# A change to a kernel

A Trainium2 kernel in raw Bass. Each change is traced through the code before it is run; then its result is given, and at the end why.

## The inputs

The reference program's inputs, by name, type and shape:

~~~text
x: float32 [2500, 512]
src: int32 [40000]
dst: int32 [40000]
edge_type_10: int32 [40000]
edge_weight: float32 [40000]
L0_gnn_Wq: float32 [2, 512, 512]
L0_gnn_bq: float32 [2, 512]
L0_gnn_Wk: float32 [2, 512, 512]
L0_gnn_bk: float32 [2, 512]
L0_gnn_Wv: float32 [2, 512, 512]
L0_gnn_bv: float32 [2, 512]
L0_gnn_Ws: float32 [2, 512, 512]
L0_gnn_bs: float32 [2, 512]
L0_gnn_W1: float32 [512, 1024]
L0_gnn_b1: float32 [1024]
L0_gnn_W2: float32 [1024, 512]
L0_gnn_b2: float32 [512]
L0_gnn_ln_g: float32 [512]
L0_gnn_ln_b: float32 [512]
~~~

## The kernel

This version passes the check below. Parts that the changes do not touch are left out, as marked.

~~~python
import concourse.bass as bass
from concourse import mybir
from contextlib import ExitStack
F32 = mybir.dt.float32
F32R = mybir.dt.float32r
BF16 = mybir.dt.bfloat16
I32 = mybir.dt.int32
ALU = mybir.AluOpType
ACT = mybir.ActivationFunctionType
AX = mybir.AxisListType
P = 128
NODES, EDGES, C, HEADS, LAYERS = 2500, 40000, 512, 8, 2
HID = 2 * C
D = C // HEADS
KC = C // P
FC = HID // P
BLOCKS = -(-NODES // P)
ROWS = BLOCKS * P
TPS = 2
SE = TPS * P
EDGE_ROWS = -(-EDGES // SE)
STEPS = EDGE_ROWS + BLOCKS - 1
# ... lines 23 to 26 left out
CT = TILES // CHUNKS
SLOTS = CT * P
HALF = 8
# ... lines 30 to 36 stand in the diff
BIG = 1e30
PAD_DST = 1 << 20
EPS = 1e-5
assert STEPS % BODY == 0 and TILES % CHUNKS == 0 and STEPS + HALF <= TABLE
class Shared:
    pass
class Phase:
    def __init__(self, nc, stack, tag):
        self.nc, self.stack, self.tag, self.sems = nc, stack, tag, []
    def sb(self, name, shape, dt=F32):
        return self.stack.enter_context(self.nc.sbuf_tensor(f"{self.tag}_{name}", shape, dt))
    def ps(self, name, shape):
        return self.stack.enter_context(self.nc.psum_tensor(f"{self.tag}_{name}", shape, F32))
    def sem(self, name):
        self.sems.append(self.nc.alloc_semaphore(f"{self.tag}_{name}"))
        return self.sems[-1]
    def give_back(self):
        self.nc.clear_and_free_semaphores(self.sems)
        self.nc.all_engine_barrier()
# ... lines 56 to 62 left out
def build_constants(nc, k):
    with ExitStack() as stack:
        ph = Phase(nc, stack, "const")
        row_i = ph.sb("row_i", [P, P], I32)
        col_i = ph.sb("col_i", [P, 1], I32)
        iotas_done, steps = ph.sem("iotas_done"), ph.sem("steps")
        with nc.Block() as block:
            @block.gpsimd
            def _(pool):
                nc.gpsimd.iota(row_i[:], pattern=[[1, P]], base=0, channel_multiplier=0).then_inc(iotas_done, 1)
                nc.gpsimd.iota(col_i[:], pattern=[[0, 1]], base=0, channel_multiplier=1).then_inc(iotas_done, 1)
            @block.vector
            def _(dve):
                link = chain(dve, steps)
                nc.vector.memset(k.ones[:], 1.0)
                nc.vector.memset(k.eps[:], EPS)
                dve.wait_ge(iotas_done, 2)
                nc.vector.tensor_copy(k.iota_row[:], row_i[:])
                link(nc.vector.tensor_copy(k.iota_col[:], col_i[:]))
                link(nc.vector.tensor_scalar(k.ident[:], k.iota_row[:], k.iota_col[:, 0:1], None, ALU.is_equal))
def build_step_tables(nc, k):
    with ExitStack() as stack:
        ph = Phase(nc, stack, "tab")
        cols = EDGE_ROWS * SE // P
# ... lines 87 to 123 left out
        big = ph.ps("big", [P, 6 * 512])
        small = ph.ps("small", [P, 512])
        ends = ph.ps("ends", [P, 512])
        dst_in, bound_in, steps = ph.sem("dst_in"), ph.sem("bound_in"), ph.sem("steps")
        counted, summed = ph.sem("counted"), ph.sem("summed")
# ... lines 129 to 136 left out
        with nc.Block() as block:
            @block.sync
            def _(sp):
                sp.dma_start(dst_i[:], k.dst.rearrange("(p c) -> p c", p=P)).then_inc(dst_in, 16)
                sp.wait_ge(local_known, 1)
                for g in range(STEP_GROUPS):
                    sp.dma_start(k.local_d[g * P * SE:(g + 1) * P * SE].rearrange("(p e) -> p e", p=P),
                                 local16[:, g, :]).then_inc(local_out, 16)
                sp.wait_ge(local_out, 16 * STEP_GROUPS)
            @block.gpsimd
            def _(pool):
                nc.gpsimd.iota(bound_i[:], pattern=[[P, BLOCKS + 1]], base=0,
                               channel_multiplier=0).then_inc(bound_in, 1)
                pool.wait_ge(rows_known, 1)
                for g in range(STEP_GROUPS):
                    at = bass.IndirectOffsetOnAxis(ap=row_i[:, g:g + 1], axis=0)
                    nc.gpsimd.indirect_dma_start(src_i[:, g, :], None, k.src, at).then_inc(src_in, 16)
                    nc.gpsimd.indirect_dma_start(sdst_i[:, g, :], None,
                                                 k.dst.rearrange("(r e) -> r e", e=SE), at).then_inc(sdst_in, 16)
# ... lines 156 to 242 left out
            def _(pe):
# ... lines 244 to 250 left out
                for which, table in enumerate((src_f, local, key)):
                    for g in range(STEP_GROUPS):
                        for t in range(TPS):
                            last = nc.tensor.transpose(pair(which, g, t), table[:, g, t * P:(t + 1) * P], k.ident[:])
                last.then_inc(turned, 1)
                pe.wait_ge(keys_ready, 1)
                for g in range(CT):
                    last = nc.tensor.transpose(big[:, g * P:(g + 1) * P],
# ... lines 259 to 265 left out
def split_product(nc, out, a_hi, a_lo, b_hi, b_lo, chunks):
    n = 3 * len(chunks)
    i = 0
    for c in chunks:
        for a, b in ((a_hi, b_hi), (a_hi, b_lo), (a_lo, b_hi)):
            last = nc.tensor.matmul(out, a(c), b(c), start=i == 0, stop=i == n - 1)
            i += 1
    return last
# ... lines 274 to 292 stand in the diff
        enc_in = [ph.sem("enc_in0"), ph.sem("enc_in1")]
        skip_in = [ph.sem("skip_in0"), ph.sem("skip_in1")] if layer else None
# ... lines 295 to 308 stand in the diff
                    if layer:
                        pe.wait_ge(x_ready, b + 1)
                    else:
                        pe.wait_ge(enc_in[u], 16 * (it + 1))
                    pe.wait_ge(lo_ready, b + 1)
                    for c in range(KC):
# ... lines 315 to 330 stand in the diff
                with pe.Fori(1, BLOCKS // 2 - 1) as it:
                    for u in range(2):
                        products(2 * it + u, u, it, False, True)
                products(BLOCKS - 2, 0, BLOCKS // 2 - 1, False, True)
                products(BLOCKS - 1, 1, BLOCKS // 2 - 1, False, False)
            @block.scalar
            def _(act):
                def load(b, u):
# ... lines 339 to 352 stand in the diff
                    act.wait_ge(raw_in[i], 16)
                    nc.scalar.activation(w[i][0][:], raw[:, i], ACT.Copy).then_inc(w_hi, 1)
                    if i == 0:
                        high_part(0, 0)
                high_part(1, 1)
                with act.Fori(1, BLOCKS // 2) as it:
                    for u in range(2):
                        load(2 * it + u, u)
                        high_part(2 * it + u, u)
            @block.vector
            def _(dve):
# ... lines 364 to 372 stand in the diff
                                            ALU.subtract).then_inc(w_lo, 1)
                def assemble(b, u, it):
                    sums = k.work[:, bass.ds(b * AGG, C)]
                    total = k.work[:, bass.ds(b * AGG + C, HEADS)]
                    nc.vector.tensor_scalar(inv[:, u, :], total, 1e-16, None, ALU.add).then_inc(steps, 1)
                    dve.wait_ge(steps, 3 * b + 1)
                    nc.vector.reciprocal(inv[:, u, :], inv[:, u, :]).then_inc(steps, 1)
                    dve.wait_ge(steps, 3 * b + 2)
                    nc.vector.tensor_tensor(x[:, u, :].rearrange("p (h d) -> p h d", h=HEADS),
                                            sums.rearrange("p (h d) -> p h d", h=HEADS),
                                            inv[:, u, :].unsqueeze(2).to_broadcast([P, HEADS, D]), ALU.mult).then_inc(steps, 1)
                    dve.wait_ge(steps, 3 * b + 3)
                    dve.wait_ge(skip_in[u], 16 * (it + 1))
                    nc.vector.tensor_tensor(x[:, u, :], x[:, u, :], skip[:, u, :], ALU.add).then_inc(x_ready, 1)
                    dve.wait_ge(x_ready, b + 1)
# ... lines 388 to 436 stand in the diff
    nc.gpsimd.tensor_copy(index[:, 0, :], sources[:, 0:n]).then_inc(index_ready, 1)
    with pool.Fori(0, STEPS // BODY) as it:
        for q in range(2):
            half = 2 * it + q
            pool.wait_ge(index_ready, half + 1)
            for s in range(HALF):
                for used in rows_used:
                    pool.wait_ge(used, HALF * half + s + 1)
                pool.sem_inc(asked, 1)
                if s == HALF - 1:
                    nc.gpsimd.tensor_copy(index[:, 1 - q, :], sources[:, bass.ds((half + 1) * n, n)]).then_inc(index_ready, 1)
                for t in range(TPS):
                    at = bass.IndirectOffsetOnAxis(ap=index[:, q, s * TPS + t:s * TPS + t + 1], axis=0)
                    nc.gpsimd.indirect_dma_start(rows[:, s, t, :], None, table, at).then_inc(k.rows_in[s], 16)
def score(nc, k, layer):
    with ExitStack() as stack:
        ph = Phase(nc, stack, f"score{layer}")
        rows = ph.sb("rows", [P, RING, TPS, C])
        index = ph.sb("index", [P, 2, HALF * TPS], I32)
# ... lines 456 to 469 stand in the diff
                gather_rows(nc, k, pool, k.k_d, rows, index, index_ready, asked, [multiplied])
            @block.sync
            def _(sp):
                def load(first, q):
# ... lines 474 to 490 stand in the diff
                            pe.wait_ge(multiplied, n + RING - 1)
                            for t in range(TPS):
                                e = (s * TPS + t) * P
# ... lines 494 to 499 stand in the diff
                    dve.wait_ge(local_in[q], 16 * times)
                    if half_done is not None:
                        dve.wait_ge(q_ready, half_done)
                    nc.vector.tensor_scalar(hot[:, q, :], local[:, q, :], k.iota_col[:, 0:1], None,
                                            ALU.is_equal).then_inc(hot_ready, 1)
                def multiply(n, s, times):
                    dve.wait_ge(k.rows_in[s % RING], 16 * TPS * (gathered_before + times))
                    dve.wait_ge(q_ready, n + HALF + 1)
                    dve.wait_ge(act_summed, n + 1)
                    dve.wait_ge(dve_summed, n + 1)
                    nc.vector.tensor_tensor(prod[:, s % PRODS], q_ps[s % 2][:], rows[:, s % RING], ALU.mult
                                            ).then_inc(multiplied, 1)
                def add_up(n, s):
                    dve.wait_ge(multiplied, n + RING + 1)
                    nc.vector.tensor_reduce(
# ... lines 515 to 537 stand in the diff
                        for t in range(TPS):
                            for h in range(DVE_HEADS1, HEADS):
                                at = prod[:, s % PRODS, t, h * D:(h + 1) * D]
                                last = nc.scalar.activation(
                                    at, at, ACT.Copy,
                                    accum_out=k.edge[:, bass.ds(n * TPS + t, 1), h:h + 1].rearrange("p a b -> p (a b)"))
                        last.then_inc(act_summed, 1)
def soften_collect(nc, k, layer):
    with ExitStack() as stack:
        ph = Phase(nc, stack, f"coll{layer}")
# ... lines 548 to 550 left out
        carry = [ph.sb(f"carry{i}", [1, HEADS, CHUNKS]) for i in range(2)]
        carry_ch = [ph.sb(f"carry_ch{i}", [1, CHUNKS, HEADS]) for i in range(2)]
        carry_col = ph.sb("carry_col", [P, 2])
# ... lines 554 to 563 stand in the diff
        carry_ready, carry_turned = ph.sem("carry_ready"), ph.sem("carry_turned")
        less_max, raised, back, steps = ph.sem("less_max"), ph.sem("raised"), ph.sem("back"), ph.sem("steps")
        e_known, cleared = ph.sem("e_known"), ph.sem("cleared")
        gathered_before = (2 * layer + 1) * STEPS // RING
        index_ready = ph.sem("index_ready")
# ... lines 569 to 574 stand in the diff
        flip = lambda x: x[:, ::-1]
        QUART = 4
        QUARTS = -(-CT // QUART)
        with nc.Block() as block:
            @block.gpsimd
# ... lines 580 to 585 stand in the diff
                for g in range(CT):
                    last = nc.tensor.transpose(big[:, g * P:(g + 1) * P], fwd[:, g * P:(g + 1) * P], k.ident[:])
                last.then_inc(turned, 1)
                pe.wait_ge(ends_ready, 1)
                nc.tensor.matmul(small[0:1, 0:P], fwd[:, SLOTS - 1:SLOTS], k.ident[:], start=True, stop=True)
                nc.tensor.matmul(small[0:1, P:2 * P], bwd[:, 0:1], k.ident[:], start=True, stop=True).then_inc(ends_turned, 1)
                pe.wait_ge(carry_ready, 1)
                for i in range(2):
                    last = nc.tensor.matmul(cols[:, i:i + 1], carry_ch[i][:].rearrange("p c h -> p (c h)"),
                                            k.ones[0:1, 0:1], start=True, stop=True)
                last.then_inc(carry_turned, 1)
                pe.wait_ge(raised, 1)
                for g in range(CT):
# ... lines 599 to 605 stand in the diff
                            pe.wait_ge(hot_ready, BODY // HOT_STEPS * it + s // HOT_STEPS + 1)
                        pe.wait_ge(ev_dve, n + RING + 1)
                        pe.wait_ge(ev_act, n + RING + 1)
                        pe.wait_ge(added, n + 1)
                        for t in range(TPS):
# ... lines 611 to 621 stand in the diff
                scan = lambda out, flags, data, first: v.tensor_tensor_scan(out, flags, data, first, ALU.add, ALU.max)
                before, after = k.fresh[:, 0:SLOTS], k.fresh[:, 1:SLOTS + 1]
# ... lines 624 to 628 left out
                scan(flip(bwd), flip(after), flip(big[:, 0:SLOTS]), -BIG).then_inc(ends_ready, 1)
# ... lines 630 to 652 left out
                def one_hot(pair, slot, free):
                    if free is not None:
                        dve.wait_ge(summed, free)
                    n = HOT_STEPS * TPS
                    nc.vector.tensor_tensor(hot[:, slot], k.iota_row[:].unsqueeze(1).to_broadcast([P, n, P]),
                                            local_flat[:, bass.ds(pair * n, n)].unsqueeze(2).to_broadcast([P, n, P]),
                                            ALU.is_equal).then_inc(hot_ready, 1)
                def weigh(n, s, times):
                    dve.wait_ge(k.rows_in[s % RING], 16 * TPS * (gathered_before + times))
# ... lines 662 to 683 stand in the diff
                    for s in range(BODY):
                        n = BODY * it + s
                        if not (last and s >= BODY - 2):
                            weigh(n + 2, (s + 2) % BODY, BODY // RING * it + (s + 2) // RING + 1)
# ... lines 688 to 700 stand in the diff
                    if n % 2 == 1:
                        m = min(QUART, CT - g)
                        act.wait_ge(back, n + 1)
                        nc.scalar.activation(scores[:, g:g + m],
                                             big[:, g * P:(g + m) * P].rearrange("p (g c h) -> p g c h", g=m, h=HEADS),
                                             ACT.Copy).then_inc(e_known, 1)
                act.wait_ge(e_known, QUARTS)
                with act.Fori(0, STEPS // BODY) as it:
# ... lines 709 to 720 stand in the diff
    GB = 4
    GROUPS = BLOCKS // GB
    GN = GB * P
    ZS = 4
    with ExitStack() as stack:
        ph = Phase(nc, stack, "mlp")
        w1 = [ph.sb(f"w1{part}", [P, KC, HID], F32R) for part in ("hi", "lo")]
        w2 = [ph.sb(f"w2{part}", [P, FC, C], F32R) for part in ("hi", "lo")]
        gain, shift, b2 = (ph.sb(n, [P, C]) for n in ("gain", "shift", "b2"))
        b1 = ph.sb("b1", [P, FC])
        skip = ph.sb("skip", [P, GB, C])
        enc = ph.sb("enc", [P, GB, C])
# ... lines 733 to 743 left out
        PIECES = 4
        with ExitStack() as early:
            raw_t = early.enter_context(nc.sbuf_tensor("mlp_raw", [P, PIECES, KC, C], F32))
        h_hi = ph.sb("h_hi", [P, FC, GN], F32R)
        h_lo = ph.sb("h_lo", [P, FC, GN], F32R)
        raw = [raw_t[:, i] for i in range(PIECES)]
        w1_v = k.W1.rearrange("(c p) n -> p c n", p=P)
        w2_v = k.W2.rearrange("(c p) n -> p c n", p=P)
        source = [w1_v[:, :, i * C:(i + 1) * C] for i in range(2)] + [w2_v[:, i * KC:(i + 1) * KC, :] for i in range(2)]
# ... lines 753 to 755 left out
        raw_in = [ph.sem(f"raw_in{i}") for i in range(PIECES)]
        w_hi, w1_lo, w2_lo = ph.sem("w_hi"), ph.sem("w1_lo"), ph.sem("w2_lo")
        skip_in, skip_free = ph.sem("skip_in"), ph.sem("skip_free")
        enc_in, enc_ready, enc_free = ph.sem("enc_in"), ph.sem("enc_ready"), ph.sem("enc_free")
        steps, var_known, std_known = ph.sem("steps"), ph.sem("var_known"), ph.sem("std_known")
# ... lines 761 to 764 left out
        stored = [ph.sem(f"stored{i}") for i in range(ZS)]
        with nc.Block() as block:
            @block.sync
            def _(sp):
# ... lines 769 to 775 stand in the diff
                        sp.wait_ge(enc_free, g)
                    rows = k.x[g * GN:(g + 1) * GN, :]
                    sp.dma_start(enc[:], rows.rearrange("(i p) c -> p i c", p=P)).then_inc(enc_in, 16)
                def store(b):
                    sp.wait_ge(out_ready, b + 1)
                    rows = min(P, NODES - b * P)
                    sp.dma_start(k.out[b * P:b * P + rows, :], z[0:rows, b % ZS, :]).then_inc(stored[b % ZS], 16)
                load_skip(0)
                for i in range(PIECES):
                    sp.dma_start(raw[i], source[i]).then_inc(raw_in[i], 16)
                with nc.allow_non_contiguous_dma(reason="a few hundred elements"):
                    sp.dma_start(b1[:], k.b1.rearrange("(c p) -> p c", p=P)).then_inc(b1_in, 16)
# ... lines 788 to 803 left out
            def _(pool):
# ... lines 805 to 842 left out
                def weight_low(i):
                    dve.wait_ge(w_hi, i + 1)
                    v.tensor_tensor(split[i][1], raw[i], split[i][0].bitcast(F32), ALU.subtract).then_inc(w1_lo, 1)
# ... lines 846 to 991 left out
            def _(pe):
                def turn(g, i):
                    b = GB * g + i
                    pe.wait_ge(y_ready, b + 1)
                    if b >= 2:
                        pe.wait_ge(y_lo, b - 1)
                    for c in range(KC):
                        last = nc.tensor.transpose(yt_ps[i % 2][:, c * P:(c + 1) * P],
                                                   y[:, g % 2, i, c * P:(c + 1) * P], k.ident[:])
                    last.then_inc(turned, 1)
# ... lines 1002 to 1012 left out
                def result(g, i):
# ... lines 1014 to 1017 left out
                    for f in range(FC):
# ... lines 1019 to 1022 left out
                        for n, (a, w) in enumerate(((h_hi, w2[0]), (h_hi, w2[1]), (h_lo, w2[0]))):
                            last = nc.tensor.matmul(z_ps[i % 2][:], a[:, f, at], w[:, f, :],
# ... lines 1025 to 1028 left out
                for g in range(GROUPS):
                    hidden(g)
                    for i in range(GB):
                        result(g, i)
                        if g + 1 < GROUPS and i in (1, 2):
                            turn(g + 1, 2 * i - 2)
                            turn(g + 1, 2 * i - 1)
def graph_attention(nc, x, src, dst, Wq, bq, Wk, bk, Wv, bv, Ws, bs, W1, b1, W2, b2, ln_g, ln_b, out):
    k = Shared()
# ... lines 1038 to 1044 stand in the diff
        k.ident, k.iota_row, k.ones = (ph.sb(n, [P, P]) for n in ("ident", "iota_row", "ones"))
        k.iota_col, k.eps = ph.sb("iota_col", [P, 1]), ph.sb("eps", [P, 1])
        k.work = ph.sb("work", [P, BLOCKS * AGG])
# ... lines 1048 to 1061 left out
                    k.edge = Phase(nc, edges, f"layer{layer}").sb("edge", [P, TILES, HEADS])
# ... lines 1063 to 1086 left out
~~~

## The check

Each version is built for the chip and then run in the instruction-level simulator with its race detector on. The run must end, and the outputs must be finite and agree with the reference within bounds. A version can fail by a data race, a semaphore race, a deadlock, NaN or inf, wrong values, a read of memory that it has not written, or a refusal by the build. The simulator fills memory that was never written with NaN and refuses most reads of bytes that still belong to an earlier tile.

## Change 1, to the kernel above

~~~diff
--- before.py
+++ after.py
@@ -30,7 +30,8 @@
 BODY = 2 * HALF
 RING = HALF
 PRODS = 4
-SUMS = 4
+EVS, SUMS = 4, 2
+SIDE_STEPS = [3, 4, 5, 6]
 HOT_STEPS, HOTS = 2, 4
 AGG = C + HEADS
 DVE_HEADS1, DVE_HEADS2 = 4, 5
@@ -274,19 +275,19 @@
 def project(nc, k, layer):
     with ExitStack() as stack:
         ph = Phase(nc, stack, f"proj{layer}")
-        OUTS = 4
+        OUTS = 2
         raw = ph.sb("raw", [P, OUTS, KC, C])
         w = [[ph.sb(f"w{i}{part}", [P, KC, C], F32R) for part in ("hi", "lo")] for i in range(OUTS)]
-        bias = ph.sb("bias", [P, OUTS, C])
+        bias = ph.sb("bias", [P, OUTS + 1, C])
         x = ph.sb("x", [P, 2, C])
         enc = ph.sb("enc", [P, 2, C]) if layer else x
         skip = ph.sb("skip", [P, 2, C]) if layer else None
         inv = ph.sb("inv", [P, 2, HEADS]) if layer else None
-        xt_hi = ph.sb("xt_hi", [P, 2, KC, P], F32R)
-        xt_lo = ph.sb("xt_lo", [P, 2, KC, P], F32R)
-        staged = ph.sb("staged", [P, 2, 3, C])
+        xt = ph.sb("xt", [P, 2, 2, KC, P], F32R)
+        k_out = ph.sb("k_out", [P, 2, C])
+        base = ph.sb("base", [P, 2, C])
         xt_ps = [ph.ps(f"xt_ps{i}", [P, C]) for i in range(2)]
-        out_ps = [ph.ps(f"out_ps{i}", [P, C]) for i in range(OUTS)]
+        out_ps = [[ph.ps(f"out_ps{u}{i}", [P, C]) for i in range(OUTS)] for u in range(2)]
         raw_in = [ph.sem(f"raw_in{i}") for i in range(OUTS)]
         w_hi, w_lo = ph.sem("w_hi"), ph.sem("w_lo")
         bias_in = ph.sem("bias_in")
@@ -295,14 +296,32 @@
         enc_free, skip_free = ph.sem("enc_free"), ph.sem("skip_free")
         x_ready, turned = ph.sem("x_ready"), ph.sem("turned")
         hi_ready, lo_ready, product = ph.sem("hi_ready"), ph.sem("lo_ready"), ph.sem("product")
-        out_done, steps, stage_free = ph.sem("out_done"), ph.sem("steps"), ph.sem("stage_free")
+        out_done, steps, stored_count = ph.sem("out_done"), ph.sem("steps"), ph.sem("stored_count")
         stored = [ph.sem("stored0"), ph.sem("stored1")]
-        node_rows = lambda b: bass.ds(b * P, P)
+        base_out = [ph.sem("base_out0"), ph.sem("base_out1")]
+        flat_xt = lambda u, part: xt[:, u, part].rearrange("p c n -> p (c n)")
         with nc.Block() as block:
             @block.gpsimd
             def _(pool):
-                for i, b in enumerate((k.bk, k.bv, k.bs, k.bq)):
+                for i, b in enumerate((k.bk, k.bq, k.bs)):
                     pool.dma_start(bias[:, i, :], b[layer].partition_broadcast(P)).then_inc(bias_in, 16)
+                pool.wait_ge(bias_in, 16 * (OUTS + 1))
+                def skip_base(b, u, it, first):
+                    if not first:
+                        pool.wait_ge(base_out[u], 16 * it)
+                    pool.wait_ge(enc_in[u], 16 * (it + 1))
+                    nc.gpsimd.tensor_tensor(base[:, u, :], enc[:, u, :], bias[:, OUTS, :], ALU.add).then_inc(enc_free, 1)
+                    pool.wait_ge(enc_free, b + 3)
+                    pool.sem_inc(stored_base, 1)
+                    pool.dma_start(k.skip_d[layer][bass.ds(b * P, P), :], base[:, u, :]).then_inc(base_out[u], 16)
+                stored_base = ph.sem("stored_base")
+                for u in range(2):
+                    skip_base(u, u, 0, True)
+                with pool.Fori(1, BLOCKS // 2) as it:
+                    for u in range(2):
+                        skip_base(2 * it + u, u, it, False)
+                for u in range(2):
+                    pool.wait_ge(base_out[u], 16 * (BLOCKS // 2))
             @block.tensor
             def _(pe):
                 def turn(b, u, it):
@@ -315,16 +334,16 @@
                         last = nc.tensor.transpose(xt_ps[u][:, c * P:(c + 1) * P], x[:, u, c * P:(c + 1) * P], k.ident[:])
                     last.then_inc(turned, 1)
                 def products(b, u, it, first, ahead):
+                    if ahead:
+                        turn(b + 1, 1 - u, it + u)
                     pe.wait_ge(lo_ready, b + 3)
                     for i in range(OUTS):
                         if first:
                             pe.wait_ge(w_lo, i + 1)
                         pe.wait_ge(out_done, OUTS * b + i + 1)
-                        split_product(nc, out_ps[i][:], lambda c: xt_hi[:, u, c, :], lambda c: xt_lo[:, u, c, :],
+                        split_product(nc, out_ps[u][i][:], lambda c: xt[:, u, 0, c, :], lambda c: xt[:, u, 1, c, :],
                                       lambda c: w[i][0][:, c, :], lambda c: w[i][1][:, c, :],
                                       range(KC)).then_inc(product, 1)
-                        if i == 1 and ahead:
-                            turn(b + 1, 1 - u, it + u)
                 turn(0, 0, 0)
                 products(0, 0, 0, True, True)
                 products(1, 1, 0, False, True)
@@ -339,14 +358,14 @@
                     first = act.snap(b * P)
                     if layer:
                         act.wait_ge(skip_free, b + 1)
-                        act.dma_start(skip[:, u, :], k.skip_d[bass.ds(first, P), :]).then_inc(skip_in[u], 16)
+                        act.dma_start(skip[:, u, :], k.skip_d[layer - 1][bass.ds(first, P), :]).then_inc(skip_in[u], 16)
                     act.wait_ge(enc_free, b + 1)
                     act.dma_start(enc[:, u, :], k.x[bass.ds(first, P), :]).then_inc(enc_in[u], 16)
                 def high_part(b, u):
                     act.wait_ge(turned, b + 1)
                     act.wait_ge(product, OUTS * b + OUTS)
-                    nc.scalar.activation(xt_hi[:, u].rearrange("p c n -> p (c n)"), xt_ps[u][:],
-                                         ACT.Copy).then_inc(hi_ready, 1)
+                    act.wait_ge(stored_count, b + 1)
+                    nc.scalar.activation(flat_xt(u, 0), xt_ps[u][:], ACT.Copy).then_inc(hi_ready, 1)
                 load(0, 0)
                 load(1, 1)
                 for i in range(OUTS):
@@ -364,9 +383,9 @@
                 dve.sem_inc(enc_free, 2)
                 dve.sem_inc(skip_free, 2)
                 dve.sem_inc(lo_ready, 2)
-                dve.sem_inc(out_done, OUTS)
+                dve.sem_inc(out_done, 2 * OUTS)
                 dve.sem_inc(product, 2 * OUTS)
-                dve.sem_inc(stage_free, 2)
+                dve.sem_inc(stored_count, 2)
                 def weight_low(i):
                     dve.wait_ge(w_hi, i + 1)
                     nc.vector.tensor_tensor(w[i][1][:], raw[:, i], w[i][0][:].bitcast(F32),
@@ -388,49 +407,62 @@
                     dve.sem_inc(skip_free, 1)
                 def low_part(b, u):
                     dve.wait_ge(hi_ready, b + 1)
-                    nc.vector.tensor_tensor(xt_lo[:, u].rearrange("p c n -> p (c n)"), xt_ps[u][:],
-                                            xt_hi[:, u].rearrange("p c n -> p (c n)").bitcast(F32),
+                    nc.vector.tensor_tensor(flat_xt(u, 1), xt_ps[u][:], flat_xt(u, 0).bitcast(F32),
                                             ALU.subtract).then_inc(lo_ready, 1)
-                def outputs(b, u, it, ahead):
-                    dve.wait_ge(stage_free, b + 1)
-                    for i in range(3):
-                        dve.wait_ge(product, OUTS * (b + 2) + i + 1)
-                        nc.vector.tensor_tensor(staged[:, u, i, :], out_ps[i][:], bias[:, i, :], ALU.add).then_inc(out_done, 1)
-                        if i == 0 and ahead and layer:
-                            assemble(b + 1, 1 - u, it + u)
-                        if i == 1 and ahead:
-                            low_part(b + 1, 1 - u)
-                    dve.wait_ge(out_done, OUTS * (b + 1) + 3)
-                    dve.wait_ge(enc_in[u], 16 * (it + 1))
-                    nc.vector.tensor_tensor(staged[:, u, 2, :], staged[:, u, 2, :], enc[:, u, :], ALU.add).then_inc(enc_free, 1)
-                    dve.wait_ge(product, OUTS * (b + 2) + 4)
-                    nc.vector.tensor_tensor(k.work[:, bass.ds(b * C, C)], out_ps[3][:], bias[:, 3, :],
+                def outputs(b, u, it, ahead, beyond):
+                    if beyond and layer:
+                        assemble(b + 2, u, it + 1)
+                    if ahead:
+                        low_part(b + 1, 1 - u)
+                    dve.wait_ge(stored_count, b + 1)
+                    dve.wait_ge(product, OUTS * (b + 2) + 1)
+                    nc.vector.tensor_tensor(k_out[:, u, :], out_ps[u][0][:], bias[:, 0, :], ALU.add).then_inc(out_done, 1)
+                    dve.wait_ge(product, OUTS * (b + 2) + 2)
+                    nc.vector.tensor_tensor(k.work[:, bass.ds(b * C, C)], out_ps[u][1][:], bias[:, 1, :],
                                             ALU.add).then_inc(out_done, 1)
                 weight_low(0)
                 if layer:
                     assemble(0, 0, 0)
                 low_part(0, 0)
-                for i in range(1, OUTS):
-                    weight_low(i)
-                dve.wait_ge(bias_in, 16 * OUTS)
+                weight_low(1)
+                if layer:
+                    assemble(1, 1, 0)
+                dve.wait_ge(bias_in, 16 * (OUTS + 1))
                 with dve.Fori(0, BLOCKS // 2 - 1) as it:
                     for u in range(2):
-                        outputs(2 * it + u, u, it, True)
-                outputs(BLOCKS - 2, 0, BLOCKS // 2 - 1, True)
-                outputs(BLOCKS - 1, 1, BLOCKS // 2 - 1, False)
+                        outputs(2 * it + u, u, it, True, True)
+                outputs(BLOCKS - 2, 0, BLOCKS // 2 - 1, True, False)
+                outputs(BLOCKS - 1, 1, BLOCKS // 2 - 1, False, False)
             @block.sync
             def _(sp):
-                for i, m in enumerate((k.Wk, k.Wv, k.Ws, k.Wq)):
+                for i, m in enumerate((k.Wk, k.Wq)):
                     sp.dma_start(raw[:, i], m[layer].rearrange("(c p) n -> p c n", p=P)).then_inc(raw_in[i], 16)
                 with sp.Fori(0, BLOCKS // 2) as it:
                     for u in range(2):
                         b = 2 * it + u
                         first = sp.snap(b * P)
-                        sp.wait_ge(out_done, OUTS * (b + 2))
-                        for i, table in enumerate((k.k_d, k.v_d, k.skip_d)):
-                            sp.dma_start(table[bass.ds(first, P), :], staged[:, u, i, :]).then_inc(stored[u], 16)
-                        sp.wait_ge(stored[u], 48 * (it + 1))
-                        sp.sem_inc(stage_free, 1)
+                        sp.wait_ge(lo_ready, b + 3)
+                        sp.dma_start(k.xt_d[bass.ds(first, P), :], xt[:, u].rearrange("p a c n -> p (a c n)").bitcast(F32)
+                                     ).then_inc(stored[u], 16)
+                        sp.wait_ge(out_done, OUTS * (b + 3))
+                        sp.dma_start(k.k_d[bass.ds(first, P), :], k_out[:, u, :]).then_inc(stored[u], 16)
+                        sp.wait_ge(stored[u], 32 * (it + 1))
+                        sp.sem_inc(stored_count, 1)
+        ph.give_back()
+def load_split(nc, sp, act, dve, source, raw, parts, raw_in, hi_done, lo_done):
+    if sp is not None:
+        sp.dma_start(raw[:], source.rearrange("(c p) n -> p c n", p=P)).then_inc(raw_in, 16)
+    if act is not None:
+        act.wait_ge(raw_in, 16)
+        nc.scalar.activation(parts[0][:], raw[:], ACT.Copy).then_inc(hi_done, 1)
+    if dve is not None:
+        dve.wait_ge(hi_done, 1)
+        nc.vector.tensor_tensor(parts[1][:], raw[:], parts[0][:].bitcast(F32), ALU.subtract).then_inc(lo_done, 1)
+def side_product(nc, out, xt, w, c, done):
+    for n, (a, b) in enumerate(((0, 0), (0, 1), (1, 0))):
+        last = nc.tensor.matmul(out, xt[:, a, c, :], w[b][:, c, :], start=c == 0 and n == 0, stop=c == KC - 1 and n == 2)
+    if c == KC - 1:
+        last.then_inc(done, 1)
 def gather_rows(nc, k, pool, table, rows, index, index_ready, asked, rows_used):
     sources = k.src_t[:].rearrange("p s t -> p (s t)")
     n = HALF * TPS
@@ -456,14 +488,24 @@
         local = ph.sb("local", [P, 2, HALF * SE], BF16)
         hot = ph.sb("hot", [P, 2, HALF * SE])
         prod = ph.sb("prod", [P, PRODS, TPS, C])
+        raw = ph.sb("raw", [P, KC, C])
+        w = [ph.sb(f"w{part}", [P, KC, C], F32R) for part in ("hi", "lo")]
+        bias = ph.sb("bias", [P, C])
+        xt = ph.sb("xt", [P, 2, KC, P], F32R)
+        v_out = ph.sb("v_out", [P, C])
         q_ps = [ph.ps(f"q_ps{i}", [P, TPS, C]) for i in range(2)]
+        v_ps = ph.ps("v_ps", [P, C])
+        gathered_before = 2 * layer * STEPS // RING
         index_ready = ph.sem("index_ready")
         asked = ph.sem("asked")
-        gathered_before = 2 * layer * STEPS // RING
         local_in = [ph.sem("local_in0"), ph.sem("local_in1")]
         hot_ready, q_ready = ph.sem("hot_ready"), ph.sem("q_ready")
         multiplied, act_summed, dve_summed = ph.sem("multiplied"), ph.sem("act_summed"), ph.sem("dve_summed")
+        raw_in, w_hi, w_lo, bias_in = ph.sem("raw_in"), ph.sem("w_hi"), ph.sem("w_lo"), ph.sem("bias_in")
+        xt_in, v_product, v_done, v_stored = ph.sem("xt_in"), ph.sem("v_product"), ph.sem("v_done"), ph.sem("v_stored")
         half_edges = HALF * SE
+        LOOPS = STEPS // BODY
+        assert 2 * (LOOPS - 1) == BLOCKS
         with nc.Block() as block:
             @block.gpsimd
             def _(pool):
@@ -474,17 +516,30 @@
                     sp.dma_start(local[:, q, :], k.local_d[bass.ds(first, half_edges)].partition_broadcast(P)
                                  ).then_inc(local_in[q], 16)
                 load(0, 0)
-                with sp.Fori(0, STEPS // BODY) as it:
+                load_split(nc, sp, None, None, k.Wv[layer], raw, w, raw_in, w_hi, w_lo)
+                sp.dma_start(bias[:], k.bv[layer].partition_broadcast(P)).then_inc(bias_in, 16)
+                def body(it, with_v):
                     for q in range(2):
-                        first = sp.snap((2 * it + q + 1) * half_edges)
-                        sp.wait_ge(hot_ready, 2 * it + q + 1)
+                        half = 2 * it + q
+                        first = sp.snap((half + 1) * half_edges)
+                        node = sp.snap(half * P)
+                        sp.wait_ge(hot_ready, half + 1)
                         load(first, 1 - q)
+                        if with_v:
+                            sp.dma_start(xt[:].rearrange("p a c n -> p (a c n)").bitcast(F32), k.xt_d[bass.ds(node, P), :]).then_inc(xt_in, 16)
+                            sp.wait_ge(v_done, half + 1)
+                            sp.dma_start(k.v_d[bass.ds(node, P), :], v_out[:]).then_inc(v_stored, 16)
+                with sp.Fori(0, LOOPS - 1) as it:
+                    body(it, True)
+                body(LOOPS - 1, False)
+                sp.wait_ge(v_stored, 16 * (BLOCKS + 1))
             @block.tensor
             def _(pe):
                 pe.sem_inc(q_ready, HALF)
-                with pe.Fori(0, STEPS // BODY) as it:
+                def body(it, with_v):
                     for q in range(2):
-                        pe.wait_ge(hot_ready, 2 * it + q + 2)
+                        half = 2 * it + q
+                        pe.wait_ge(hot_ready, half + 2)
                         for s in range(HALF):
                             n = BODY * it + HALF * q + s
                             node_block = pe.value_load(k.block_row[0:1, bass.ds(n, 1)], min_val=0, max_val=BLOCKS - 1)
@@ -494,6 +549,16 @@
                                 last = nc.tensor.matmul(q_ps[s % 2][:, t, :], hot[:, q, e:e + P],
                                                         k.work[:, bass.ds(node_block * C, C)], start=True, stop=True)
                             last.then_inc(q_ready, 1)
+                            if with_v and s in SIDE_STEPS:
+                                c = SIDE_STEPS.index(s)
+                                if c == 0:
+                                    pe.wait_ge(xt_in, 16 * (half + 1))
+                                    pe.wait_ge(v_done, half + 1)
+                                side_product(nc, v_ps[:], xt, w, c, v_product)
+                pe.wait_ge(w_lo, 1)
+                with pe.Fori(0, LOOPS - 1) as it:
+                    body(it, True)
+                body(LOOPS - 1, False)
             @block.vector
             def _(dve):
                 def one_hot(half_done, q, times):
@@ -515,23 +580,38 @@
                         k.edge[:, bass.ds(n * TPS, TPS), 0:DVE_HEADS1],
                         prod[:, s % PRODS, :, 0:DVE_HEADS1 * D].rearrange("p t (h d) -> p t h d", d=D), AX.X, ALU.add
                     ).then_inc(dve_summed, 1)
+                def take_v(half):
+                    dve.wait_ge(v_product, half + 1)
+                    dve.wait_ge(v_stored, 16 * (half + 1))
+                    nc.vector.tensor_tensor(v_out[:], v_ps[:], bias[:], ALU.add).then_inc(v_done, 1)
                 dve.sem_inc(multiplied, RING)
                 dve.sem_inc(dve_summed, PRODS)
                 dve.sem_inc(hot_ready, 1)
+                dve.sem_inc(v_stored, 16)
                 one_hot(None, 0, 1)
-                with dve.Fori(0, STEPS // BODY) as it:
+                load_split(nc, None, None, dve, k.Wv[layer], raw, w, raw_in, w_hi, w_lo)
+                dve.wait_ge(bias_in, 16)
+                def body(it, with_v):
                     for q in range(2):
+                        half = 2 * it + q
                         n = BODY * it + HALF * q
-                        multiply(n, 0, 2 * it + q + 1)
-                        one_hot(HALF * (2 * it + q) + HALF, 1 - q, it + q + 1)
-                        for s in range(1, HALF):
-                            multiply(n + s, s, 2 * it + q + 1)
-                            add_up(n + s - 1, s - 1)
+                        for s in range(HALF):
+                            multiply(n + s, s, half + 1)
+                            if s > 0:
+                                add_up(n + s - 1, s - 1)
+                            if s == HALF // 2:
+                                one_hot(HALF * half + HALF, 1 - q, it + q + 1)
+                        if with_v:
+                            take_v(half)
                         add_up(n + HALF - 1, HALF - 1)
+                with dve.Fori(0, LOOPS - 1) as it:
+                    body(it, True)
+                body(LOOPS - 1, False)
             @block.scalar
             def _(act):
                 act.sem_inc(act_summed, PRODS)
-                with act.Fori(0, STEPS // BODY) as it:
+                load_split(nc, None, act, None, k.Wv[layer], raw, w, raw_in, w_hi, w_lo)
+                with act.Fori(0, LOOPS) as it:
                     for s in range(BODY):
                         n = BODY * it + s
                         act.wait_ge(multiplied, n + RING + 1)
@@ -554,10 +634,15 @@
         rows = ph.sb("rows", [P, RING, TPS, C])
         index = ph.sb("index", [P, 2, HALF * TPS], I32)
         hot = ph.sb("hot", [P, HOTS, HOT_STEPS * TPS, P])
-        ev = ph.sb("ev", [P, SUMS, TPS, AGG])
+        ev = ph.sb("ev", [P, EVS, TPS, AGG])
+        raw = ph.sb("raw", [P, KC, C])
+        w = [ph.sb(f"w{part}", [P, KC, C], F32R) for part in ("hi", "lo")]
+        xt = ph.sb("xt", [P, 2, KC, P], F32R)
+        skip = ph.sb("skip", [P, 2, C])
         banks = ph.ps("banks", [P, 8, 512])
         flat_banks = banks[:].rearrange("p b n -> p (b n)")
-        big, small, cols = flat_banks[:, 0:6 * 512], banks[:, 6, :], banks[:, 7, :]
+        big, small, cols = flat_banks[:, 0:6 * 512], banks[:, 6, 0:2 * P], banks[:, 6, 2 * P:2 * P + 2]
+        skip_ps = banks[:, 7, :]
         sums = [banks[:, 2 * i:2 * i + 2, 0:AGG // 2] for i in range(SUMS)]
         sorted_out, turned = ph.sem("sorted_out"), ph.sem("turned")
         ends_ready, ends_turned = ph.sem("ends_ready"), ph.sem("ends_turned")
@@ -569,6 +654,12 @@
         asked = ph.sem("asked")
         hot_ready, ev_dve, ev_act = ph.sem("hot_ready"), ph.sem("ev_dve"), ph.sem("ev_act")
         summed, added = ph.sem("summed"), ph.sem("added")
+        raw_in, w_hi, w_lo = ph.sem("raw_in"), ph.sem("w_hi"), ph.sem("w_lo")
+        xt_in, skip_product, skip_done = ph.sem("xt_in"), ph.sem("skip_product"), ph.sem("skip_done")
+        base_in = [ph.sem("base_in0"), ph.sem("base_in1")]
+        skip_stored = [ph.sem("skip_stored0"), ph.sem("skip_stored1")]
+        LOOPS = STEPS // BODY
+        assert 2 * (LOOPS - 1) == BLOCKS
         scores = k.edge[:].rearrange("p (c g) h -> p g c h", g=CT)
         local_flat = k.local_t[:].rearrange("p s t -> p (s t)")
         flat = lambda x: x[:].rearrange("p h c -> p (h c)")
@@ -580,6 +671,22 @@
             def _(pool):
                 nc.gpsimd.memset(k.work[:], 0.0).then_inc(cleared, 1)
                 gather_rows(nc, k, pool, k.v_d, rows, index, index_ready, asked, [ev_dve, ev_act])
+            @block.sync
+            def _(sp):
+                load_split(nc, sp, None, None, k.Ws[layer], raw, w, raw_in, w_hi, w_lo)
+                for u in range(2):
+                    sp.sem_inc(skip_stored[u], 16)
+                with sp.Fori(0, LOOPS - 1) as it:
+                    for u in range(2):
+                        b = 2 * it + u
+                        first = sp.snap(b * P)
+                        sp.wait_ge(skip_stored[u], 16 * (it + 1))
+                        sp.dma_start(skip[:, u, :], k.skip_d[layer][bass.ds(first, P), :]).then_inc(base_in[u], 16)
+                        sp.dma_start(xt[:].rearrange("p a c n -> p (a c n)").bitcast(F32), k.xt_d[bass.ds(first, P), :]).then_inc(xt_in, 16)
+                        sp.wait_ge(skip_done, b + 2)
+                        sp.dma_start(k.skip_d[layer][bass.ds(first, P), :], skip[:, u, :]).then_inc(skip_stored[u], 16)
+                for u in range(2):
+                    sp.wait_ge(skip_stored[u], 16 * (BLOCKS // 2 + 1))
             @block.tensor
             def _(pe):
                 pe.wait_ge(sorted_out, 1)
@@ -599,7 +706,7 @@
                     last = nc.tensor.transpose(big[:, g * P:(g + 1) * P], bwd[:, g * P:(g + 1) * P], k.ident[:])
                     if g % QUART == QUART - 1 or g == CT - 1:
                         last.then_inc(back, 1)
-                with pe.Fori(0, STEPS // BODY) as it:
+                def body(it, with_skip):
                     for s in range(BODY):
                         n = BODY * it + s
                         if s % HOT_STEPS == 0:
@@ -611,11 +718,23 @@
                             m = hot[:, s // HOT_STEPS % HOTS, (s % HOT_STEPS) * TPS + t, :]
                             for part in range(2):
                                 last = nc.tensor.matmul(sums[s % SUMS][:, part, :], m,
-                                                        ev[:, s % SUMS, t, part * AGG // 2:(part + 1) * AGG // 2],
+                                                        ev[:, s % EVS, t, part * AGG // 2:(part + 1) * AGG // 2],
                                                         start=t == 0, stop=t == TPS - 1)
                         last.then_inc(summed, 1)
+                        if with_skip and s % HALF in SIDE_STEPS:
+                            half = 2 * it + s // HALF
+                            c = SIDE_STEPS.index(s % HALF)
+                            if c == 0:
+                                pe.wait_ge(xt_in, 16 * (half + 1))
+                                pe.wait_ge(skip_done, half + 1)
+                            side_product(nc, skip_ps, xt, w, c, skip_product)
+                pe.wait_ge(w_lo, 1)
+                with pe.Fori(0, LOOPS - 1) as it:
+                    body(it, True)
+                body(LOOPS - 1, False)
             @block.vector
             def _(dve):
+                dve.sem_inc(skip_done, 1)
                 dve.sem_inc(ev_dve, RING)
                 link = chain(dve, steps)
                 v = nc.vector
@@ -662,22 +781,27 @@
                     dve.wait_ge(summed, n + 1)
                     cut = DVE_HEADS2 * D
                     nc.vector.tensor_tensor(
-                        ev[:, s % SUMS, :, 0:cut].rearrange("p t (h d) -> p t h d", d=D),
+                        ev[:, s % EVS, :, 0:cut].rearrange("p t (h d) -> p t h d", d=D),
                         rows[:, s % RING, :, 0:cut].rearrange("p t (h d) -> p t h d", d=D),
                         k.edge[:, bass.ds(n * TPS, TPS), 0:DVE_HEADS2].unsqueeze(3).to_broadcast([P, TPS, DVE_HEADS2, D]),
                         ALU.mult).then_inc(ev_dve, 1)
+                def take_skip(half, u, it):
+                    dve.wait_ge(skip_product, half + 1)
+                    dve.wait_ge(base_in[u], 16 * (it + 1))
+                    nc.vector.tensor_tensor(skip[:, u, :], skip_ps, skip[:, u, :], ALU.add).then_inc(skip_done, 1)
                 def add(n, s):
                     node_block = dve.value_load(k.block_row[0:1, bass.ds(n, 1)], min_val=0, max_val=BLOCKS - 1)
                     at = k.work[:, bass.ds(node_block * AGG, AGG)].rearrange("p (b n) -> p b n", b=2)
-                    dve.wait_ge(summed, n + SUMS + 1)
+                    dve.wait_ge(summed, n + EVS + 1)
                     dve.wait_ge(added, n + SUMS)
                     nc.vector.tensor_tensor(at, at, sums[s % SUMS], ALU.add).then_inc(added, 1)
-                dve.sem_inc(summed, SUMS)
+                dve.sem_inc(summed, EVS)
                 dve.sem_inc(added, SUMS)
                 for pair in range(HOTS - 1):
                     one_hot(pair, pair, None)
                 dve.wait_ge(e_known, QUARTS)
                 dve.wait_ge(cleared, 1)
+                load_split(nc, None, None, dve, k.Ws[layer], raw, w, raw_in, w_hi, w_lo)
                 weigh(0, 0, 1)
                 weigh(1, 1, 1)
                 def body(it, last):
@@ -688,13 +812,16 @@
                         add(n, s)
                         if s % HOT_STEPS == HOT_STEPS - 1:
                             pair = s // HOT_STEPS
-                            one_hot(BODY // HOT_STEPS * it + pair + HOTS - 1, (pair + HOTS - 1) % HOTS, n + SUMS + 1 - HOT_STEPS)
-                with dve.Fori(0, STEPS // BODY - 1) as it:
+                            one_hot(BODY // HOT_STEPS * it + pair + HOTS - 1, (pair + HOTS - 1) % HOTS, n + EVS + 1 - HOT_STEPS)
+                        if not last and s % HALF == HALF - 1:
+                            take_skip(2 * it + s // HALF, s // HALF, it)
+                with dve.Fori(0, LOOPS - 1) as it:
                     body(it, False)
-                body(STEPS // BODY - 1, True)
+                body(LOOPS - 1, True)
             @block.scalar
             def _(act):
                 act.sem_inc(ev_act, RING)
+                load_split(nc, None, act, None, k.Ws[layer], raw, w, raw_in, w_hi, w_lo)
                 act.wait_ge(less_max, 1)
                 nc.scalar.activation(bwd[:], fwd[:], ACT.Exp, scale=float(D) ** -0.5).then_inc(raised, 1)
                 for n, g in enumerate(range(0, CT, QUART)):
@@ -709,12 +836,12 @@
                     for s in range(BODY):
                         n = BODY * it + s
                         act.wait_ge(summed, n + 1)
-                        nc.scalar.activation(ev[:, s % SUMS, :, C:AGG], k.edge[:, bass.ds(n * TPS, TPS), :], ACT.Copy)
+                        nc.scalar.activation(ev[:, s % EVS, :, C:AGG], k.edge[:, bass.ds(n * TPS, TPS), :], ACT.Copy)
                         act.wait_ge(k.rows_in[s % RING], 16 * TPS * (BODY // RING * it + (gathered_before + s // RING + 1)))
                         for t in range(TPS):
                             for h in range(DVE_HEADS2, HEADS):
                                 last = nc.scalar.activation(
-                                    ev[:, s % SUMS, t, h * D:(h + 1) * D], rows[:, s % RING, t, h * D:(h + 1) * D], ACT.Copy,
+                                    ev[:, s % EVS, t, h * D:(h + 1) * D], rows[:, s % RING, t, h * D:(h + 1) * D], ACT.Copy,
                                     scale=k.edge[:, bass.ds(n * TPS + t, 1), h:h + 1].rearrange("p a b -> p (a b)"))
                         last.then_inc(ev_act, 1)
 def finish(nc, k):
@@ -769,7 +896,7 @@
                 def load_skip(g):
                     if g > 0:
                         sp.wait_ge(skip_free, g)
-                    rows = k.skip_d[g * GN:(g + 1) * GN, :]
+                    rows = k.skip_d[LAYERS - 1][g * GN:(g + 1) * GN, :]
                     sp.dma_start(skip[:], rows.rearrange("(i p) c -> p i c", p=P)).then_inc(skip_in, 16)
                 def load_enc(g):
                     if g > 0:
@@ -1038,7 +1165,9 @@
     k.x, k.src, k.dst, k.out = x, src, dst, out
     k.Wq, k.bq, k.Wk, k.bk, k.Wv, k.bv, k.Ws, k.bs = Wq, bq, Wk, bk, Wv, bv, Ws, bs
     k.W1, k.b1, k.W2, k.b2, k.ln_g, k.ln_b = W1, b1, W2, b2, ln_g, ln_b
-    k.k_d, k.v_d, k.skip_d = (nc.dram_tensor(n, [ROWS, C], F32).ap() for n in ("k_rows", "v_rows", "skip_rows"))
+    k.k_d, k.v_d = (nc.dram_tensor(n, [ROWS, C], F32).ap() for n in ("k_rows", "v_rows"))
+    k.skip_d = [nc.dram_tensor(f"skip_rows{layer}", [ROWS, C], F32).ap() for layer in range(LAYERS)]
+    k.xt_d = nc.dram_tensor("x_turned", [ROWS, 2 * C], F32).ap()
     k.local_d = nc.dram_tensor("local_dst", [TABLE * SE], BF16).ap()
     with ExitStack() as stack:
         ph = Phase(nc, stack, "all")
~~~

### Trace

1. Hunks in order.
 - Constants: `EVS, SUMS = 4, 2` and `SIDE_STEPS`.
 - `project`: two products (K, Q) instead of four. `out_ps[u][i]` takes four banks, `xt` merges hi and lo, `k_out` and `base` are new, and Pool builds `enc + bias` into `skip_d[layer]`. `stored_count`, `base_out` and `stored_base` are new, and `give_back` ends the phase.
 - New helpers `load_split` and `side_product`.
 - `score`: the V projection runs beside the scores, with `raw`, `w`, `bias`, `xt`, `v_out`, `v_ps` and semaphores `xt_in, v_product, v_done, v_stored`.
 - `soften_collect`: the skip projection, with `skip_ps` in bank 7, `cols` moved into bank 6, `sums` halved and `ev` at `EVS`.
 - `finish` and the setup: `skip_d` becomes a list, and `xt_d` is new.

2. Sizes. `BLOCKS` = 20, `EDGE_ROWS` = 157, `STEPS` = 176, `LOOPS` = 11. The assertion `2 * (LOOPS - 1) == BLOCKS` reads 20 == 20. PSUM in `project` is 2 + 4 banks; in `score` it is 4 + 1. The printed SBUF tiles of `score` come to 106,624 bytes per partition. With `work` (41,600) and `edge` (352 × 8 × 4 = 11,264) that stays far below 208 KiB.

3. `project`, layer 0: `enc` is `x`. Pool alone now increments `enc_free`, while PE also reads `x`. Can `load(b, u)` overwrite `x[u]` before `turn(b - 2)` has read it? On ACT, `load(b)` follows `high_part(b - 1)`, which did `act.wait_ge(turned, b + 1)` with its own b, so `turned` ≥ b and turns 0 to b-1 are complete. That wait covers block b-2.

4. `xt` and the outputs. `high_part(b)` needs `product` ≥ 2b + 2 with a seed of 4, so 2b - 2 real products, that is blocks up to b-2. It also needs `stored_count` ≥ b + 1 with a seed of 2, so stores up to b-2. For `out_ps[u][0]`, `out_done` ≥ 2b + 1 with a seed of 4 gives 2b - 3 real increments, the last being K of block b-2. The reuse is exact. `k_out` is held by `stored_count` in the same way.

5. `project`, layer 1: does `assemble(b + 2)` at the head of `outputs(b)` close a cycle? It needs `load(b + 2)`, which follows `high_part(b + 1)`. That needs `turn(b + 1)`, products up to b-1 and stores up to b-1. Turn b+1 needs `assemble(b + 1)`, done in `outputs(b - 1)` or before the loop. Store b-1 needs `out_done` ≥ 2(b + 2) with seed 4, which is 2b real, done by `outputs(b - 1)`. At b = 0 the seeds serve. Assemblies run 0, 1, then 2 to 19. The write of `work[b*512 : b*512+512]` comes after the reads up to block b+2, held by the `x_ready` wait. There is no cycle.

6. Pool's base. `enc_free` ≥ b + 3 needs the seed of 2 and b + 1 of Pool's own increments, so the sum has landed before the DMA is issued. Reuse of `base[u]` waits for `base_out[u]` ≥ 16·it, and the tail waits for 160 on each. `stored_base` is assigned before the first call of `skip_base`.

7. `score`, the existing stream. `one_hot` now runs at s == 4 and still needs `q_ready` ≥ 8·half + 8, seed 8, so all matmuls of the earlier halves; PE starts the next half only after `hot_ready` ≥ half + 3. For half 0 the value needed is 2: seed 1 plus the first `one_hot`. This stream moves on by itself.

8. `score`, the V stream at half 0. On PE at s = 3, c = 0:
 `pe.wait_ge(xt_in, 16 * (half + 1))` and `pe.wait_ge(v_done, half + 1)`, that is `xt_in` ≥ 16 and `v_done` ≥ 1.
 SP has issued the first `xt` load once `hot_ready` ≥ 1, so `xt_in` reaches 16. Who brings `v_done` to 1? The only increment printed is in `take_v`: `...ALU.add).then_inc(v_done, 1)`.

9. Is there a seed? DVE seeds `multiplied`, `dve_summed`, `hot_ready` and `v_stored` by 16. PE seeds only `q_ready`, ACT only `act_summed`; SP and Pool (`gather_rows`) seed neither. `v_done` comes from `ph.sem("v_done")` in this phase. The sibling in `soften_collect` has `dve.sem_inc(skip_done, 1)` with SP waiting for `b + 2`. Here SP waits for `half + 1` before storing `v_out`, which fits an unseeded count where `take_v(half)` makes it half + 1. PE's `half + 1` fits a seeded one. The two do not agree.

10. Following it through: `take_v(0)` first does `dve.wait_ge(v_product, 1)`. `v_product` is incremented by `side_product` at c = 3, which PE reaches only after its wait at c = 0. PE waits for `v_done` ≥ 1 from DVE, and DVE waits for `v_product` ≥ 1 from PE. Before that, DVE's `multiply(4, ...)` needs `q_ready` ≥ 4 + 9 = 13, while PE has given 8 + 4 = 12 after step 3. So DVE already stops at step 4, and `take_v` is not even reached. SP sits at `v_done` ≥ 1 too. No other engine can raise any of these values, so the stop does not depend on timing.

11. `soften_collect`, briefly. PE at step n needs `added` ≥ n + 1, seed 2, so adds up to n-2, matching two `sums`. `weigh` needs `summed` ≥ n + 1, seed 4, so products up to n-4, matching four `ev`. `one_hot` needs `summed` ≥ n + 3, so products up to n-2, which frees the reused pair. At half 0 PE needs `skip_done` ≥ 1, and the seed gives it. SP's `b + 2` means that `take_skip(b)` has ended, so the single `xt` buffer is free for the next load. Matmuls into `cols` and `small` share bank 6, but each is a single group, and `first_mm` clears bits and not data, as the Trainium skill's PSUM page states. Some reads of `small` lie in lines left out.

12. Weighing. The layer-0 projection traces clean and comes first. The `score` phase of layer 0 then stops on every schedule at the fourth step of the first half, because PE's wait for `v_done` ≥ 1 depends on a product that PE itself has not begun. No race or earlier refusal was found in the printed lines. The forecast is a deadlock.

Verdict before the run: it deadlocks (chance of passing: 3 in 100).

### Result

The version deadlocked.

~~~text
DeadlockException: Deadlock detected!
simulate(): machine quiescent with 11 timeline(s) still parked — deadlock:
  Core 0: DVE waits for PE, PE waits for DVE.
  The program has branches, so an instruction said to be still to come may never run.
  Core 0: DVE is stuck at I-1972 (RegisterAlu, just before kernel.py:575): score0_q_ready (Sem115) is 12 and must be >= 13. PE I-1175 (Matmult, kernel.py:549) adds 1 on each pass of its loop, and PE is stuck in that loop at I-1260; 31 more instructions would add to it.
  Core 0: PE is stuck at I-1260 (Matmult, kernel.py:463): score0_v_done (Sem125) is 0 and must be >= 1. DVE I-2058 (TensorTensor, kernel.py:586) would add 1, but comes 27 instructions after I-1972, where DVE is stuck; 1 more instruction would add to it.
  Core 0: ACT is stuck at I-14692 (FusedRegOps, just before kernel.py:621): score0_multiplied (Sem116) is 12 and must be >= 13. DVE I-1909 (TensorTensor, kernel.py:575) adds 1 on each pass of its loop, and DVE is stuck in that loop at I-1972; 31 more instructions would add to it.
  Core 0: PL is stuck at I-1029 (EventSemaphore, just before kernel.py:482): score0_multiplied (Sem116) is 12 and must be >= 13. DVE I-1909 (TensorTensor, kernel.py:575) adds 1 on each pass of its loop, and DVE is st
~~~

## Trying a fix

Steps 8 to 10 found it: `score0_v_done` is 0 where PE needs 1, and DVE is held at `score0_q_ready` 12 against 13. A repair must supply the missing first count, as `skip_done` has, and raise SP's unseeded wait by one so that it still follows `take_v(half)`.

~~~diff
--- before.py
+++ after.py
@@ -528,5 +528,5 @@
                         if with_v:
                             sp.dma_start(xt[:].rearrange("p a c n -> p (a c n)").bitcast(F32), k.xt_d[bass.ds(node, P), :]).then_inc(xt_in, 16)
-                            sp.wait_ge(v_done, half + 1)
+                            sp.wait_ge(v_done, half + 2)
                             sp.dma_start(k.v_d[bass.ds(node, P), :], v_out[:]).then_inc(v_stored, 16)
                 with sp.Fori(0, LOOPS - 1) as it:
@@ -589,4 +589,5 @@
                 dve.sem_inc(hot_ready, 1)
                 dve.sem_inc(v_stored, 16)
+                dve.sem_inc(v_done, 1)
                 one_hot(None, 0, 1)
                 load_split(nc, None, None, dve, k.Wv[layer], raw, w, raw_in, w_hi, w_lo)
~~~

With the seed, PE's `half + 1` means that `take_v(half - 1)` has read `v_ps`, and SP's `half + 2` means that `take_v(half)` has written `v_out` and that `xt` is free. The last SP wait is for 21, which is the seed and 20 sums. The space total is unchanged. The remaining risk is a fault in `soften_collect` or layer 1, hidden until now by the early stop; the printed counts there hold, so a pass is likely. Chance of passing: 85 in 100.

The patched version passed the check.

The run confirms that the patch removes the stop and that `soften_collect` and layer 1, hidden by it, also pass; the patched version was not run on a chip. The patch cures the fault, adds no order beyond what the buffers need and gives up no part of the change. Each of its two lines is not proven alone, since no run had only one. By the code the seed ends the stop, and SP's raised wait keeps the store behind `take_v(half)`. The sentence that a repair must supply the first count is too strict: with no seed and with SP's `half + 1` left alone, PE could wait for `half` instead (not run).

## Why change 1 failed

The rule comes from the code: a wait for a free buffer on the first trip needs a seed or a threshold one lower, or must be left out on that trip, as `skip_base` does with `if not first:`. Before the change V was computed in `project`, where `dve.sem_inc(out_done, OUTS)` gave the first trip its count.

With the seed alone, SP could store `v_out` before it is written and reload `xt` under PE (not run). A chip would hang too in the failing version, since by the code no engine can then raise `v_done` or `q_ready`.

The trace in hindsight. The forecast was right, and by the right cause: steps 8 to 10 decided it. Step 3 is false in "Pool alone now increments `enc_free`": DVE also adds 2 with `dve.sem_inc(enc_free, 2)`, which step 6 counts. Step 2 does not print a tile count, but its 352 for `edge` rests on the left-out line that sets `TILES`. Step 11 rests partly on left-out reads of `small`, as it says. Its reading that the seeded `skip_done` with `b + 2` is sound agrees with the pass of the patched version, where those lines are unchanged, and `v_done` now follows the same pattern. The trace named no second fault, and the run showed none.

To carry over. When work is put into a loop behind a wait that guards reuse of a buffer, find what meets that wait on the first trip, and check that every other waiter on the same semaphore counts from the same seed.
